# A change to a kernel

A Trainium2 kernel in raw Bass. Each change is traced through the code before it is run; then its result is given, and at the end why.

## The inputs

From the reference program:

~~~python
kernel_name = 'mk_conv_preact_d2_conv_nchw128_fa776f'
_drawn_inputs = setup_inputs
def setup_inputs(seed: int = 0):
    np.random.seed(seed)
    _w = jnp.asarray
    def _rec_inputs():
        import jax
        import jax.numpy as jnp
        _gk = jax.random.key(seed)
        x = -0.0003929 + 0.9999 * jax.random.normal(jax.random.fold_in(_gk, 1), (8, 128, 128, 128), jnp.float32)
        return x
    x = _rec_inputs()
    def _L0_conv_setup():
        import jax, jax.numpy as jnp
        import numpy as np
        HEADS = 4
        DIM_HEAD = 32
        DIM = 128
        HIDDEN = HEADS * DIM_HEAD
        key = jax.random.key(seed)
        k1, k2, k3, k4 = jax.random.split(key, 4)
        B, C, H, W = (8, DIM, 128, 128)
        x = jax.random.normal(k1, (B, C, H, W), dtype=jnp.float32)
        w_qkv = jax.random.normal(k2, (3 * HIDDEN, DIM), dtype=jnp.float32) * (1.0 / np.sqrt(DIM))
        w_out = jax.random.normal(k3, (DIM, HIDDEN), dtype=jnp.float32) * (1.0 / np.sqrt(HIDDEN))
        b_out = jax.random.normal(k4, (DIM,), dtype=jnp.float32) * 0.01
        return {'x': x, 'w_qkv': w_qkv, 'w_out': w_out, 'b_out': b_out}
    _L0_conv_all = _L0_conv_setup()
    _L0_conv_in = {k: v for k, v in _L0_conv_all.items() if k in ('w_qkv', 'w_out', 'b_out', )}
    del _L0_conv_all
    def _L1_conv_setup():
        import jax, jax.numpy as jnp
        import numpy as np
        K = 3
        OUT = 128
        PAD = K // 2
        key = jax.random.key(seed)
        k1, k2 = jax.random.split(key)
        x = jax.random.normal(k1, (32, 128, 56, 56), dtype=jnp.float32)
        weight = jax.random.normal(k2, (K * K * OUT, 128), dtype=jnp.float32) * 0.05
        return {'x': x, 'weight': weight}
    _L1_conv_all = _L1_conv_setup()
    _L1_conv_in = {k: v for k, v in _L1_conv_all.items() if k in ('weight', )}
    del _L1_conv_all
    return {
        "x": x,
        "L0_conv_w_qkv": _L0_conv_in["w_qkv"],
        "L0_conv_w_out": _L0_conv_in["w_out"],
        "L0_conv_b_out": _L0_conv_in["b_out"],
        "L1_conv_weight": _L1_conv_in["weight"],
    }
def setup_inputs(seed=0):
    import zlib
    import numpy as np
    out = dict(_drawn_inputs(seed))
    spreads = {}
    factors = {'L0_conv_b_out': 6.295}
    for name, (base, spread) in spreads.items():
        noise = np.random.default_rng([zlib.crc32(name.encode()), seed]).standard_normal(out[name].shape)
        drawn = base * np.exp(spread * noise) if base else spread * noise
        out[name] = jnp.asarray(drawn.astype(out[name].dtype))
    for name, factor in factors.items():
        out[name] = (out[name] * factor).astype(out[name].dtype)
    return out
~~~

## The kernel

This version passes the check below. Parts that the changes do not touch are left out, as marked.

~~~python
from contextlib import ExitStack
import numpy as np
import concourse.bass as bass
import concourse.mybir as mybir
IMAGES, CH, HEIGHT, WIDTH = 8, 128, 128, 128
PIXELS = HEIGHT * WIDTH
GROUPS = 32
HEADS = 4
KSIZE = 3
EPS = 1e-5
HUGE = 3.0e38
HALF = 512
BLOCK = 2 * HALF
BLOCKS = PIXELS // BLOCK
HALVES = 2 * BLOCKS
ALL_BLOCKS = IMAGES * BLOCKS
SUB = HALF // 128
# ... lines 18 to 24 stand in the diff
QUADS = TILE_ROWS // 4
UNITS = 6
PAIRS = UNITS // 2
CONV_BANKS = 3
PADDED = WIDTH + 2
COLUMNS = (0, 2, 1)
CENTRE = slice((KSIZE - 1) * CH, KSIZE * CH)
# ... lines 32 to 34 left out
P1, P2 = 2.0, 4.0
FAR = 1.0 / (2.0 * P2 * (P2 - 1.0))
NEAR = 1.0 / (2.0 * (1.0 - P2))
TAPS = ((FAR, P1 * FAR, P2 * FAR), (FAR, -P1 * FAR, P2 * FAR), (NEAR, NEAR, NEAR), (NEAR, -NEAR, NEAR),
# ... lines 39 to 53 stand in the diff
    return t >= LAST_TILE and 2 * pair in NATIVE_UNITS
def unit_events(k):
    t, i = divmod(k, UNITS)
    ahead = t + 1 < ALL_TILES
    first, last = t % TILES == 0, t % TILES == TILES - 1
    out = [("unit", k)]
    split_last = not native_pair(t, 2)
    if i == 0:
        out += [("high", t, 2)] if t and split_last else []
        out += [] if first else [("edge", t - 1)]
        out += [("differences", t + 1)] if ahead else []
    elif i == 1:
        out += [("take_far", t)]
        out += [] if first else [("send", t - 1)]
        out += [("low", t, 2)] if t and split_last else []
        out += [("far", t + 1)] if ahead else []
    elif i == 2:
        out += [("far_sums", t)]
# ... lines 72 to 78 stand in the diff
        out += [("near_sums", t)]
        out += [("row_end", t)] if first else []
# ... lines 81 to 87 stand in the diff
              9: [("near", 0), ("low", 0, 0)], 10: [("ends", 0), ("load_tile", 2), ("high", 0, 1)],
              11: [("low", 0, 1), ("high", 0, 2)], 12: [("low", 0, 2)]}
def moment_events(q, b):
    if b == 0:
        q, b = q - 1, BLOCKS
    if q < 0 or (q == 0 and b == HEAD_BLOCKS):
        return []
    return [(what, q, n) for n, group in enumerate(groups_of(q)) if group[-1] == b - 1 for what in ("cov", "add_cov")]
def compose_events(p, units):
    out = [("compose", p, u) for u in units]
# ... lines 98 to 103 stand in the diff
    for b in range(BLOCKS):
# ... lines 105 to 110 stand in the diff
        out.append(("load", b + RING))
        for _ in range(0 if b > 11 else 2 if b % 3 == 2 else 1):
# ... lines 113 to 118 stand in the diff
    out = []
    p = q - 1
    def chain(n):
        out.extend([("chain", p, n), ("fold", p, n + 1)])
    if q == IMAGES:
        units = iter(range(UNITS_PER_BLOCK * (q * BLOCKS - BLOCKS - LAG), UNITS * ALL_TILES))
        out += moment_events(q, 0) + [("second", p)]
        for n in range(CHAIN):
            chain(n)
            out.extend(unit_events(next(units)))
            out += [("root", p)] if n == 7 else []
        out += compose_events(p, (0, 1, 2)) + compose_events(p, (3, 4, 5))
        for k in units:
            out.extend(unit_events(k))
# ... lines 133 to 139 stand in the diff
        chained, composes = b < LAG, b == LAG
        def work(n):
            out.extend(unit_events(first_unit + n) if first_unit >= 0 else [])
# ... lines 143 to 149 left out
        if q + 1 < IMAGES:
# ... lines 151 to 154 left out
        out += [("second", p)] if b == 0 else []
        if composes:
            out.extend(compose_events(p, (3, 4, 5)))
        out += [("turn", s, 1)]
# ... lines 159 to 164 stand in the diff
            work(0)
# ... lines 166 to 186 stand in the diff
    ALU, ACT = mybir.AluOpType, mybir.ActivationFunctionType
    ctx = ExitStack()
    with ctx:
# ... lines 190 to 193 left out
        def sem(name):
            return ctx.enter_context(nc.semaphore(name))
        x_ring = sb("x_ring", [CH, RING, BLOCK])
# ... lines 197 to 201 left out
        points = sb("points", [CH, UNITS, QUADS, WIDTH])
# ... lines 203 to 213 left out
        far_sum = sb("far_sum", [CH, QUADS, 4, WIDTH])
        stage = sb("stage", [CH, 2, QUADS, 4, WIDTH])
        e_block = sb("e_block", [CH, 2, BLOCK])
        et = sb("et", [128, 2, 2, SUB, CH])
        xt = sb("xt", [128, 2, 2 * SUB, GRAM])
        x_parts = sb("x_parts", [128, 2, 2 * SUB, 2, CH], f32r)
        gram = sb("gram", [CH, GRAM])
        cov = sb("cov", [CH, 2 * CH])
        neg_max = sb("neg_max", [CH, 5])
        alpha = sb("alpha", [CH, 4])
        wk_raw = sb("wk_raw", [CH, CH])
        wk_now = sb("wk_now", [CH, CH])
        wv_sb = sb("wv_sb", [CH, CH])
        wq_sb = sb("wq_sb", [CH, CH])
        wo_sb = sb("wo_sb", [CH, CH])
        ident = sb("ident", [CH, CH])
        gmat = sb("gmat", [CH, CH])
        mask = sb("mask", [CH, CH])
# ... lines 232 to 235 left out
        second = sb("second", [CH, CH])
        form = sb("form", [CH, CH])
        moments = sb("moments", [CH, 2])
# ... lines 239 to 255 left out
        b_sb = sb("b_sb", [CH, 1])
# ... lines 257 to 275 left out
        key_ps = wide_ps[:, 0:2, :].rearrange("c h n -> c (h n)")
        xt_ps, et_ps = wide_ps[:, 2, :], wide_ps[:, 3, :]
# ... lines 278 to 287 stand in the diff
        head_turned = sem("head_turned")
        head_moved = sem("head_moved")
        head_summed = sem("head_summed")
        weights_step = sem("weights_step")
        first_stats = sem("first_stats")
# ... lines 293 to 312 left out
        xt_ready = sem("xt_ready")
# ... lines 314 to 317 left out
        part_low_ready = sem("part_low_ready")
        cov_done = sem("cov_done")
        cov_added = sem("cov_added")
        second_ready = sem("second_ready")
# ... lines 322 to 346 left out
        row_fixed = sem("row_fixed")
        far_summed = sem("far_summed")
        near_summed = sem("near_summed")
        origin_added = sem("origin_added")
# ... lines 351 to 356 stand in the diff
            return ap.rearrange("c (t w) -> c t w", w=WIDTH)
        scratch = stage.rearrange("c s t r w -> c (s t r w)")
        def taps_of(n):
            return scratch[:, n * KSIZE * CH:(n + 1) * KSIZE * CH]
        def pair_of(buf, pair):
            return buf[:, 2 * pair:2 * pair + 2].rearrange("c u t w -> c (u t) w")
# ... lines 363 to 370 stand in the diff
            p, r = divmod(t, TILES)
            return image[p, :, r * TILE_ROWS * WIDTH:(r + 1) * TILE_ROWS * WIDTH]
        def windows_split(t, pair):
            if t < LAST_TILE:
                return PAIRS * t + pair + 1
            split = [n for n in range(PAIRS) if not native_pair(t, n)]
            return PAIRS * LAST_TILE + len(split) * (t - LAST_TILE) + split.index(pair) + 1
        def weights_made(p, u):
            if p + 1 < IMAGES:
# ... lines 380 to 382 left out
            return weights_low, UNITS * p + sum(1 for n in range(u + 1) if n not in NATIVE_UNITS)
# ... lines 384 to 388 left out
        def first_place(n):
            kind, m = FIRST_PLACES[n]
            if kind == "ring":
# ... lines 392 to 404 stand in the diff
        block = ctx.enter_context(nc.Block())
        @block.sync
        def _(sp):
            def load_block(s):
                q, b = divmod(s, BLOCKS)
                sp.dma_start(x_ring[:, s % RING, :], x[q, :, b * BLOCK:(b + 1) * BLOCK]).then_inc(ring_loaded[s % RING], 16)
            def load_pair(n):
                q, b = divmod(n, BLOCKS)
                sp.dma_start(x_pair[:, n % 2, :], x[1 + q, :, b * BLOCK:(b + 1) * BLOCK]).then_inc(pair_loaded[n % 2], 16)
            def load_tile(t):
                p, r = divmod(t, TILES)
                top, bottom = r == 0, r == TILES - 1
                low, high = (1 if top else 0), (TILE_ROWS + 1 if bottom else TILE_ROWS + 2)
                begin = (r * TILE_ROWS - 1 + low) * WIDTH
                sp.dma_start(x_tile[:, t % 2, low:high, :].rearrange("c r w -> c (r w)"),
                             x[p, :, begin:begin + (high - low) * WIDTH]).then_inc(tile_loaded[t % 2], 16)
                if top:
                    sp.dma_start(x_tile[:, t % 2, 0, :], zeros[:, :]).then_inc(tile_loaded[t % 2], 16)
# ... lines 423 to 432 stand in the diff
            sp.wait_ge(constants_set, CONSTANTS)
            sp.wait_ge(head_turned, 2 * HEAD_BLOCKS)
            for q in range(IMAGES + 1):
                for what, *at in step_events(q):
                    if what == "load":
                        if at[0] < ALL_BLOCKS:
                            sp.wait_ge(xt_done, 2 * (at[0] - RING) + 2)
                            load_block(at[0])
                    elif what == "load_stat":
                        if at[0] < BLOCKS * (IMAGES - 1):
                            sp.wait_ge(stat_done[at[0] % 2], at[0] // 2)
                            load_pair(at[0])
                    elif what == "load_tile":
                        t = at[0]
                        if t < ALL_TILES:
# ... lines 448 to 459 stand in the diff
                pe.matmul(ps_out, w_hi, m_hi, start=start, stop=False)
                pe.matmul(ps_out, w_hi, m_lo, start=False, stop=False)
                return pe.matmul(ps_out, w_lo, m_hi, start=False, stop=stop)
            def compose(p, u):
# ... lines 464 to 466 left out
                elif p:
                    pe.wait_ge((near_summed, origin_added, edge_added)[u], TILES * p)
                bank = conv_ps[:, u % CONV_BANKS, :]
                if u < WITH_CENTRE:
                    pe.matmul(bank[:, 0:2 * CH], a_dev[:, :], base[:, u, 0:2 * CH], start=True, stop=True)
                    last = pe.matmul(bank[:, 2 * CH:3 * CH], a_dev[:, :], wc_made[:, u, :], start=True, stop=True)
                else:
                    last = pe.matmul(bank[:, 0:3 * CH], a_dev[:, :], base[:, u, :], start=True, stop=True)
                last.then_inc(composed, 1)
            def unit(k):
                t, i = divmod(k, UNITS)
                p = t // TILES
                native = native_pair(t, i // 2)
# ... lines 480 to 498 left out
                for c in range(KSIZE):
                    w, dx = slice(c * CH, (c + 1) * CH), COLUMNS[c]
                    if native:
                        last = pe.matmul(rows(conv_ps[:, k % CONV_BANKS, :]), native_weights(i)[:, w],
                                         native_window(t, i)[:, :, dx:dx + WIDTH], start=(c == 0), stop=(c == KSIZE - 1))
                        continue
                    last = three(rows(conv_ps[:, k % CONV_BANKS, :]), wc_hi[:, i, w], wc_lo[:, i, w],
                                 win_hi[:, i, :, dx:dx + WIDTH], win_lo[:, i, :, dx:dx + WIDTH], c == 0, c == KSIZE - 1)
                last.then_inc(unit_done, 1)
            def key(s):
# ... lines 509 to 513 left out
                for h in range(2):
                    last = pe.matmul(key_ps[:, h * HALF:(h + 1) * HALF], wk_now[:, :],
                                     x_ring[:, s % RING, h * HALF:(h + 1) * HALF], start=True, stop=True)
                last.then_inc(key_done, 1)
            def turn(s, h):
# ... lines 519 to 521 left out
                for i in range(SUB):
                    last = pe.transpose(xt_ps[:, i * 128:(i + 1) * 128],
                                        x_ring[:, s % RING, h * HALF + i * 128:h * HALF + (i + 1) * 128], ident[:, :])
                last.then_inc(xt_done, 1)
# ... lines 526 to 528 left out
                for i in range(SUB):
                    last = pe.transpose(et_ps[:, i * 128:(i + 1) * 128],
                                        e_block[:, s % 2, h * HALF + i * 128:h * HALF + (i + 1) * 128], ident[:, :])
                last.then_inc(et_done, 1)
            def gram_product(s):
                q, b = divmod(s, BLOCKS)
                if s:
                    pe.wait_ge(gram_added, s)
                    pe.wait_ge(cov_added, moments_before(q, b))
# ... lines 538 to 541 left out
                if q + 1 < IMAGES and b == (13 if q else 12):
# ... lines 543 to 545 left out
                for h in range(2):
                    pe.wait_ge(xt_ready, 2 * s + h + 1)
                    pe.wait_ge(et_ready, 2 * s + h + 1)
                    for i in range(SUB):
                        last = pe.matmul(gram_ps[:, 0:GRAM], et[:, s % 2, h, i, :], xt[:, s % 2, SUB * h + i, :],
                                         start=(h == 0 and i == 0), stop=(h == 1 and i == SUB - 1))
# ... lines 552 to 558 stand in the diff
                pe.wait_ge(cov_added, groups_until(q) + n)
                if follower == BLOCKS and q + 1 < IMAGES:
                    pe.wait_ge(chain_in, CHAIN * q + 2)
                elif follower == 14 and q and q + 1 < IMAGES:
                    pe.wait_ge(var_eps_ready, q + 2)
                elif follower <= LAG:
                    pe.wait_ge(*(None, (chain_in, CHAIN * (q - 1) + 5), (chain_in, CHAIN * (q - 1) + 8),
# ... lines 566 to 582 stand in the diff
            def chain(p, n):
                pe.wait_ge(chain_in, CHAIN * p + n + 1)
                if p + 1 == IMAGES:
                    pe.wait_ge(cov_added, groups_until(IMAGES))
                elif n % 3 == 1:
                    pe.wait_ge(cov_added, moments_before(p + 1, n // 3))
                elif n % 3 == 2:
                    pe.wait_ge(gram_added, BLOCKS * (p + 1) + n // 3 + 1)
                if n == 0:
                    last = pe.transpose(mat_ps, gram[:, 1:GRAM], ident[:, :])
                elif n == 1:
                    last = pe.matmul(mat_ps, wv_sb[:, :], chain_sb[:, :], start=True, stop=True)
                elif n == 2:
                    last = pe.matmul(mat_ps, chain_sb[:, :], wo_sb[:, :], start=True, stop=True)
                elif n == 3:
                    last = pe.matmul(mat_ps, wq_sb[:, :], chain_sb[:, :], start=True, stop=True)
                elif n == 4:
                    pe.transpose(mat_ps, a_full[:, :], ident[:, :])
                    last = pe.matmul(vec_ps[:, MEANS:MEANS + 2], a_full[:, :], means[:, p % 2, :], start=True, stop=True)
                elif n == 5:
                    last = column(GROUP, gmat[:, :], x1_means[:, :])
                elif n == 6:
                    pe.wait_ge(second_ready, p + 1)
                    last = pe.matmul(mat_ps, a_full[:, :], second[:, :], start=True, stop=True)
                elif n == 7:
                    last = column(VAR1, gmat[:, :], square_mean[:, :])
                else:
                    for g, u in enumerate((2, 4, 5)):
                        for c in range(KSIZE):
                            centre = u < WITH_CENTRE and c == KSIZE - 1
                            last = column(TAP_SUMS + KSIZE * g + c, wc_made[:, u, :] if centre else base[:, u, c * CH:(c + 1) * CH],
                                          offset_dev[:, :])
                last.then_inc(chain_out, 1)
            def step(q):
                for what, *at in step_events(q):
# ... lines 618 to 631 left out
                    elif what == "mean":
                        pe.wait_ge(moments_ready, at[0] + 1)
                        pe.wait_ge(gram_added, BLOCKS * (at[0] - 1) + (12 if at[0] == 1 else 13))
                        pe.wait_ge(cov_added, moments_before(at[0] - 1, 12))
                        column(MEAN, gmat[:, :], moments[:, 0:1]).then_inc(mean_done, 1)
                    elif what == "variance":
                        pe.wait_ge(var_in_ready, at[0] + 1)
                        pe.wait_ge(gram_added, BLOCKS * (at[0] - 1) + (13 if at[0] == 1 else 14))
                        pe.wait_ge(cov_added, moments_before(at[0] - 1, 13))
                        column(VAR, gmat[:, :], var_in[:, :]).then_inc(var_done, 1)
            def head_turn(n):
                pe.wait_ge(*first_signal(n))
                for h in range(2):
                    if n:
                        pe.wait_ge(head_moved, 2 * (n - 1) + h + 1)
                    for i in range(SUB):
                        last = pe.transpose(head_banks[h][:, i * 128:(i + 1) * 128],
                                            first_place(n)[:, h * HALF + i * 128:h * HALF + (i + 1) * 128], ident[:, :])
                    last.then_inc(head_turned, 1)
            def head_moments(n):
                pe.wait_ge(head_moved, 2 * n + 2)
                for i in range(2 * SUB):
# ... lines 654 to 665 stand in the diff
            pe.wait_ge(var_in_ready, 1)
            column(VAR, gmat[:, :], var_in[:, :]).then_inc(var_done, 1)
            key(0)
            for q in range(IMAGES + 1):
# ... lines 670 to 680 stand in the diff
                for h in range(2):
                    act.wait_ge(head_turned, 2 * n + h + 1)
                    act.activation(xt[:, n % 2, SUB * h:SUB * (h + 1), 1:GRAM], head_banks[h].rearrange("n (s c) -> n s c", c=CH),
                                   ACT.Identity).then_inc(head_moved, 1)
            act.wait_ge(constants_set, CONSTANTS)
            def exp_block(s):
                b = s % BLOCKS
                act.wait_ge(max_ready, s + 1)
                act.activation(e_block[:, s % 2, :], key_ps, ACT.Exp, bias=neg_max[:, b % 4:b % 4 + 1],
# ... lines 690 to 693 left out
            def evict(s, h):
                n = 2 * s + h
                if s < 2:
# ... lines 697 to 706 stand in the diff
                               ACT.Identity).then_inc(xt_ready, 1)
                act.wait_ge(et_done, n + 1)
                act.activation(et[:, s % 2, h, :, :], et_ps.rearrange("n (s c) -> n s c", c=CH), ACT.Identity).then_inc(et_ready, 1)
# ... lines 710 to 719 stand in the diff
                if j == 0:
                    act.wait_ge(pivot_ready, i - 1)
# ... lines 722 to 727 left out
            def high(t, pair):
                if t:
                    act.wait_ge(unit_done, UNITS * (t - 1) + 2 * pair + 2)
                act.wait_ge(points_ready, PAIRS * t + pair + 1)
                act.activation(inner(pair_of(win_hi, pair)), pair_of(points, pair), ACT.Identity).then_inc(win_hi_ready, 1)
# ... lines 733 to 736 left out
            def take_far(t):
                act.wait_ge(unit_done, UNITS * t + 1)
                if t:
                    act.wait_ge(far_summed, t)
                act.activation(far_sb[:, :], conv_ps[:, 0, :], ACT.Identity)
                act.activation(far2_sb[:, :], conv_ps[:, 0, :], ACT.Identity, scale=P1).then_inc(far_taken, 1)
            def take_near(t):
# ... lines 744 to 750 left out
            def row_end(t):
# ... lines 752 to 755 left out
            def step(q):
                for what, *at in step_events(q):
# ... lines 758 to 768 left out
                    elif what == "weights_high":
                        p, u = at
                        act.wait_ge(composed, UNITS * p + u + 1)
                        made = wc_hi[:, u, :]
                        if p + 1 == IMAGES and u in NATIVE_UNITS:
                            made = native_weights(u)
# ... lines 775 to 788 left out
        def _(dve):
            def then(signal, value, instruction):
                instruction.then_inc(signal, 1)
                dve.wait_ge(signal, value)
# ... lines 793 to 852 left out
            def take_deviation(i):
                dve.wait_ge(mean_done, i + 1)
                group = vec_ps[:, MEAN:MEAN + 1]
# ... lines 856 to 861 left out
            def take_eps(i):
                dve.wait_ge(var_done, i + 1)
                dve.tensor_scalar(var_eps[:, :], vec_ps[:, VAR:VAR + 1], EPS, None, ALU.add).then_inc(var_eps_ready, 1)
            def scale_key(i):
# ... lines 866 to 868 left out
                dve.tensor_scalar(wk_now[:, :], wk_raw[:, :], rstd[:, i % 2:i % 2 + 1], -1.0, ALU.mult,
                                  ALU.mult).then_inc(wk_ready, 1)
            def running_max(s):
# ... lines 872 to 876 left out
                dve.tensor_scalar(e_block[:, s % 2, :], key_ps, 1.0, neg_max[:, before:before + 1],
                                  ALU.mult, ALU.min, accum_out=neg_max[:, b % 4:b % 4 + 1]).then_inc(max_ready, 1)
            def add_gram(s):
                q, b = divmod(s, BLOCKS)
                dve.wait_ge(gram_done, s + 1)
                if b == 0:
                    dve.tensor_copy(gram[:, :], gram_ps[:, 0:GRAM]).then_inc(gram_added, 1)
# ... lines 884 to 886 left out
                dve.scalar_tensor_tensor(out=gram[:, :], in0=gram[:, :], scalar=alpha[:, b % 4:b % 4 + 1],
                                         in1=gram_ps[:, 0:GRAM], op0=ALU.mult, op1=ALU.add).then_inc(gram_added, 1)
            def part_low(s):
                dve.wait_ge(part_high_ready, splits(s))
# ... lines 891 to 918 stand in the diff
                now = p % 2
                mean, scale = means[:, now, 0:1], rstd[:, now:now + 1]
                if n:
                    dve.wait_ge(chain_out, CHAIN * p + n)
                if n == 0:
                    dve.wait_ge(gram_added, BLOCKS * (p + 1))
                    then(denom_ready, p + 1, dve.reciprocal(denom_inv[:, :], gram[:, 0:1]))
                    dve.tensor_scalar(gram[:, 1:GRAM], gram[:, 1:GRAM], denom_inv[:, 0:1], None, ALU.mult).then_inc(chain_in, 1)
                elif n == 1:
                    dve.tensor_scalar(chain_sb[:, :], mat_ps, mean, scale, ALU.subtract, ALU.mult).then_inc(chain_in, 1)
                elif n == 2:
                    dve.tensor_tensor(chain_sb[:, :], mat_ps, mask[:, :], ALU.mult).then_inc(chain_in, 1)
                elif n == 3:
                    dve.tensor_copy(chain_sb[:, :], mat_ps).then_inc(chain_in, 1)
                elif n == 4:
                    dve.scalar_tensor_tensor(out=a_full[:, :], in0=mat_ps, scalar=scale, in1=ident[:, :],
                                             op0=ALU.mult, op1=ALU.add).then_inc(chain_in, 1)
# ... lines 936 to 942 left out
                elif n == 6:
                    group = vec_ps[:, GROUP:GROUP + 1]
# ... lines 945 to 963 left out
            def root(p):
# ... lines 965 to 979 left out
            def far(t):
                dve.wait_ge(differences_ready, t + 1)
                made = [points[:, u] for u in range(2)]
                if native_pair(t, 0):
                    window_free(t, 0)
                    made = [native_window(t, u)[:, :, 1:1 + WIDTH] for u in range(2)]
# ... lines 986 to 997 left out
            def ends(t):
                dve.wait_ge(outer_ready, t + 1)
                made = points[:, 4:6]
                if native_pair(t, 2):
                    window_free(t, 2)
                    made = native_win[:, t % 2, 2:4, :, 1:1 + WIDTH]
                dve.scalar_tensor_tensor(out=made, in0=diffs[:, 0:2], scalar=P2, in1=diffs[:, 2:4],
                                         op0=ALU.mult, op1=ALU.subtract).then_inc(points_ready, 1)
            def low(t, pair):
                dve.wait_ge(win_hi_ready, windows_split(t, pair))
                dve.tensor_tensor(inner(pair_of(win_lo, pair)), pair_of(points, pair),
                                  inner(pair_of(win_hi, pair)).bitcast(f32), ALU.subtract).then_inc(win_lo_ready, 1)
            def far_sums(t):
                dve.wait_ge(unit_done, UNITS * t + 2)
                dve.wait_ge(far_taken, t + 1)
                if t:
                    dve.wait_ge(far_stored, 16 * t)
                product = rows(conv_ps[:, 1, :])
                dve.tensor_tensor(far_sum[:, :, 0], rows(far_sb[:, :]), product, ALU.add)
                dve.scalar_tensor_tensor(out=far_sum[:, :, 1], in0=product, scalar=-P1, in1=rows(far2_sb[:, :]),
                                         op0=ALU.mult, op1=ALU.add).then_inc(far_summed, 1)
            def near_sums(t):
                dve.wait_ge(unit_done, UNITS * t + 4)
                dve.wait_ge(near_taken, t + 1)
                if t >= 2:
                    dve.wait_ge(stage_added[t % 2], 16 * (t // 2))
                product = rows(conv_ps[:, 0, :])
                dve.tensor_tensor(stage[:, t % 2, :, 2], rows(near_sb[:, :]), product, ALU.add)
                dve.tensor_tensor(stage[:, t % 2, :, 1], rows(near_sb[:, :]), product, ALU.subtract).then_inc(near_summed, 1)
            def origin(t):
# ... lines 1028 to 1030 left out
                    dve.wait_ge(row_fixed, 2 * (t // TILES) + 1)
                dve.tensor_tensor(stage[:, t % 2, :, 0], stage[:, t % 2, :, 2], rows(conv_ps[:, 1, :]),
                                  ALU.add).then_inc(origin_added, 1)
            def edge(t):
                dve.wait_ge(unit_done, UNITS * t + 6)
                dve.wait_ge(near_summed, t + 1)
                if t % TILES == TILES - 1:
# ... lines 1038 to 1047 stand in the diff
                    if what in tile_work:
                        tile_work[what](*at)
                    elif what == "stat":
                        if at[0] == 1 or at[1] % 2:
                            statistics(*at)
                    elif what == "weights_low":
                        p, u = at
                        if p + 1 == IMAGES and u in NATIVE_UNITS:
# ... lines 1056 to 1059 left out
            for n in range(BLOCKS):
# ... lines 1061 to 1064 left out
                    ins = dve.bn_stats(x_stats[:, 6 * j:6 * j + 6], first_place(n)[:, h * HALF:(h + 1) * HALF])
                ins.then_inc(first_stats, 1)
# ... lines 1067 to 1073 stand in the diff
            running_max(0)
            for q in range(IMAGES + 1):
                step(q)
        @block.gpsimd
        def _(pool):
# ... lines 1079 to 1081 left out
            pool.memset(xt[:, :, :, 0:1], 1.0).then_inc(constants_set, 1)
# ... lines 1083 to 1144 left out
~~~

## The check

Each version is built for the chip and then run in the instruction-level simulator with its race detector on. The run must end, and the outputs must be finite and agree with the reference within bounds. A version can fail by a data race, a semaphore race, a deadlock, NaN or inf, wrong values, a read of memory that it has not written, or a refusal by the build. The simulator fills memory that was never written with NaN and refuses most reads of bytes that still belong to an earlier tile.

## Change 1, to the kernel above

~~~diff
--- before.py
+++ after.py
@@ -18,7 +18,7 @@
 GRAM = 1 + CH
 RING = 4
 FIRST_PLACES = tuple([("ring", n) for n in range(4)] + [("points", n) for n in range(3)] + [("tiles", n) for n in range(4)]
-                     + [("pair", n) for n in range(2)] + [("points", n) for n in range(3)])
+                     + [("pair", n) for n in range(2)] + [("e_block", n) for n in range(2)] + [("et", 0)])
 TILE_ROWS = 16
 TILES = HEIGHT // TILE_ROWS
 ALL_TILES = IMAGES * TILES
@@ -39,15 +39,14 @@
         (1.0 / P2, 0.0, 0.0), (0.0, 0.0, 1.0))
 WITH_CENTRE = 4
 MOMENT_GROUPS = tuple((b, b + 1) for b in range(0, BLOCKS, 2))
-NATIVE_BLOCKS = 0
-HEAD_BLOCKS = 11
-FIRST_GROUPS = (tuple(range(HEAD_BLOCKS)),) + tuple((b,) for b in range(HEAD_BLOCKS, BLOCKS))
+HEAD_BLOCKS = 8
+FIRST_GROUPS = (tuple(range(HEAD_BLOCKS)),) + MOMENT_GROUPS[HEAD_BLOCKS // 2:]
 def groups_of(q):
     return MOMENT_GROUPS if q else FIRST_GROUPS
 def groups_until(q):
     return sum(len(groups_of(i)) for i in range(q))
-def moments_native(q, b):
-    return q == 0 or b < NATIVE_BLOCKS
+def in_head(q, b):
+    return q == 0 and b < HEAD_BLOCKS
 LAST_TILE = ALL_TILES - TILES
 NATIVE_UNITS = (0, 1)
 def native_pair(t, pair):
@@ -72,7 +71,7 @@
         out += [("high", t + 1, 0)] if ahead and not native_pair(t + 1, 0) else []
         out += [("weighted", t + 1)] if ahead else []
     elif i == 3:
-        out += [("take_near", t), ("far_rows", t)]
+        out += [("take_near", t)] + ([("far_rows", t)] if t < ALL_TILES - 1 else [])
         out += [("low", t + 1, 0)] if ahead and not native_pair(t + 1, 0) else []
         out += [("near", t + 1)] if ahead else []
     elif i == 4:
@@ -81,7 +80,10 @@
         out += [("high", t + 1, 1), ("outer", t + 1)] if ahead else []
     else:
         out += [("origin", t)]
-        out += [("row_end", t), ("edge", t), ("send", t)] if last else []
+        if t == ALL_TILES - 1:
+            out += [("first_rows", t), ("row_end", t), ("edge", t), ("last_row", t)]
+        elif last:
+            out += [("row_end", t), ("edge", t), ("send", t)]
         out += [("low", t + 1, 1), ("ends", t + 1), ("load_tile", t + 3)] if ahead else []
     return out
 FIRST_TILE = {6: [("differences", 0)], 7: [("far", 0), ("outer", 0)], 8: [("weighted", 0), ("high", 0, 0)],
@@ -98,6 +100,9 @@
     for u in units:
         out += [("weights_high", p, u), ("weights_low", p, u)]
     return out
+def stat_events(q, b):
+    i, j = (q + 1, b + 4) if b < 12 else (q + 2, b - 12)
+    return [("stat", i, j), ("load_stat", BLOCKS * (i - 1) + j + 2)] if i < IMAGES else []
 def first_step_events():
     out = [("load_tile", 0), ("load_tile", 1)]
     pending = iter(range(BLOCKS))
@@ -105,6 +110,7 @@
         out += [("key", b + 1), ("turn", b, 0), ("max", b + 1), ("evict", b, 0), ("exp", b + 1)]
         out += [("gram", b - 1), ("add_gram", b - 1)] if b else [("add_cov", 0, 0)]
         out += [("turn", b, 1), ("evict", b, 1)]
+        out += [] if b < HEAD_BLOCKS else [("split", b)]
         out += moment_events(0, b) if b else []
         out += {12: [("mean", 1), ("deviation", 1)], 13: [("variance", 1), ("eps", 1)], 14: [("scale_key", 1)]}.get(b, [])
         out += [("prepare", b - 1)] if 1 <= b < 6 else []
@@ -113,6 +119,8 @@
             j = next(pending)
             out += [("stat", 1, j), ("load_stat", j + 2)]
         out += [("moments", 1)] if b == 11 else []
+        out += [("pivot", 2)] if b == 12 else []
+        out += stat_events(0, b) if b > 11 else []
         out += FIRST_TILE.get(b, [])
     return out + [("gram", BLOCKS - 1), ("add_gram", BLOCKS - 1), ("fold", 0, 0)]
 def step_events(q):
@@ -133,7 +141,6 @@
         return out
     if q == 0:
         return first_step_events()
-    pending = iter(range(BLOCKS))
     for b in range(BLOCKS):
         s = BLOCKS * q + b
         first_unit = UNITS_PER_BLOCK * (s - BLOCKS - LAG)
@@ -159,6 +166,9 @@
         if chained:
             chain(3 * b + 1)
         out += [("max", s + 1)] if s + 1 < ALL_BLOCKS else []
+        if b == 12 and q + 1 < IMAGES:
+            out += [("moments", q + 1)]
+            out += [("pivot", q + 2)] if q + 2 < IMAGES else []
         out += [("scale_key", q + 1)] if q + 1 < IMAGES and b == 14 else []
         out += [("evict", s, 1)]
         if composes:
@@ -166,21 +176,14 @@
         work(1)
         out += [("gram", s)]
         out += [("exp", s + 1)] if s + 1 < ALL_BLOCKS else []
-        out += [] if moments_native(q, b) else [("split", s)]
         out += [("root", p)] if chained and b == LAG - 1 else []
-        out += [("add_gram", s)]
+        out += [("add_gram", s), ("split", s)]
         out += [("fold", q, 0)] if b == BLOCKS - 1 else []
         work(2)
         if chained:
             chain(3 * b + 2)
         out.append(("load", s + RING))
-        if q + 1 < IMAGES:
-            out += [("pivot", q + 1)] if b == 0 else []
-            for _ in range(0 if b > 11 else 2 if b % 3 == 2 else 1):
-                j = next(pending)
-                out += [("stat", q + 1, j), ("load_stat", BLOCKS * q + j + 2)]
-            out += [("moments", q + 1)] if b == 12 else []
-    assert next(pending, None) is None or q + 1 == IMAGES
+        out += stat_events(q, b)
     return out
 def build(nc, x, w_key, w_value, w_query, w_out, b_out, w_top, w_middle, w_bottom, identity, group_mean, head_mask, out):
     f32, f32r = mybir.dt.float32, mybir.dt.float32r
@@ -278,10 +281,11 @@
         head_banks, head_cov_ps = (xt_ps, et_ps), conv_ps[:, 0, 0:CH]
         mat_ps, cov_ps, vec_ps = gram_ps[:, 0:CH], gram_ps[:, 2 * CH:4 * CH], gram_ps[:, 192:192 + 32]
         MEANS, GROUP, VAR1, TAP_SUMS, MEAN, VAR = 0, 2, 3, 4, 13, 14
+        ident_loaded = sem("ident_loaded")
         weights_loaded = sem("weights_loaded")
         conv_weights_loaded = sem("conv_weights_loaded")
         constants_set = sem("constants_set")
-        first_loaded = [sem(f"first_loaded{n}") for n in range(9)]
+        first_loaded = [sem(f"first_loaded{n}") for n in range(BLOCKS - RING)]
         ring_loaded = [sem(f"ring_loaded{n}") for n in range(RING)]
         pair_loaded = [sem(f"pair_loaded{n}") for n in range(2)]
         tile_loaded = [sem(f"tile_loaded{n}") for n in range(2)]
@@ -351,6 +355,8 @@
         edge_added = sem("edge_added")
         far_rows_made = sem("far_rows_made")
         far_stored = sem("far_stored")
+        last_rows_made = sem("last_rows_made")
+        last_stored = sem("last_stored")
         stage_added = [sem(f"stage_added{n}") for n in range(2)]
         CONSTANTS = 10
         def rows(ap):
@@ -363,8 +369,7 @@
         def inner(buf):
             return buf[:, :, 1:1 + WIDTH]
         def splits(s):
-            q, b = divmod(s, BLOCKS)
-            return (BLOCKS - NATIVE_BLOCKS) * (q - 1) + b - NATIVE_BLOCKS + 1
+            return s - HEAD_BLOCKS + 1
         def moments_before(q, b):
             return groups_until(q) + sum(1 for group in groups_of(q) if group[-1] < max(b, HEAD_BLOCKS if q == 0 else 0))
         def rows_of(image, t):
@@ -392,13 +397,15 @@
                 return x_ring[:, m, :]
             if kind == "pair":
                 return x_pair[:, m, :]
+            if kind == "e_block":
+                return e_block[:, m, :]
+            if kind == "et":
+                return et.rearrange("c b h s n -> c (b h s n)")[:, 0:BLOCK]
             whole = points.rearrange("c u t w -> c (u t w)") if kind == "points" else x_tile.rearrange("c b r w -> c (b r w)")
             return whole[:, m * BLOCK:(m + 1) * BLOCK]
         def first_signal(n):
             kind, m = FIRST_PLACES[n]
-            if kind == "ring":
-                return ring_loaded[m], 16
-            return first_loaded[m + {"points": 0, "tiles": 3, "pair": 7}[kind]], 32 if n > 12 else 16
+            return ring_loaded[m] if kind == "ring" else first_loaded[n - RING], 16
         def tile_value(t):
             p, r = divmod(t, TILES)
             return 16 * ((TILES // 2 + 1) * p + r // 2 + 1 + (1 if r % 2 == 0 or r == TILES - 1 else 0))
@@ -423,10 +430,9 @@
                 if bottom:
                     sp.dma_start(x_tile[:, t % 2, TILE_ROWS + 1, :], zeros[:, :]).then_inc(tile_loaded[t % 2], 16)
             for n in range(BLOCKS):
-                if n > 12:
-                    sp.wait_ge(first_stats, n - 8)
-                    sp.wait_ge(head_turned, 2 * (n - 8))
                 sp.dma_start(first_place(n), x[0, :, n * BLOCK:(n + 1) * BLOCK]).then_inc(first_signal(n)[0], 16)
+            for n, src in enumerate((w_top, w_middle, w_bottom)):
+                sp.dma_start(taps_of(n), src).then_inc(conv_weights_loaded, 16)
             for n in range(2):
                 sp.wait_ge(first_stats, 12 + n)
                 load_pair(n)
@@ -448,12 +454,18 @@
                             if t >= 2:
                                 sp.wait_ge(points_ready, PAIRS * (t - 1))
                             load_tile(t)
+                    elif what in ("first_rows", "last_row"):
+                        made = slice(0, 3) if what == "first_rows" else slice(3, 4)
+                        sp.wait_ge(last_rows_made, 1 if what == "first_rows" else 2)
+                        sp.dma_start(rows_of(out, at[0]).rearrange("c (t r w) -> c t r w", r=4, w=WIDTH)[:, :, made],
+                                     stage[:, at[0] % 2, :, made]).then_inc(last_stored, 16)
                     elif what == "far_rows":
                         sp.wait_ge(far_rows_made, at[0] + 1)
                         sp.dma_start(rows_of(out, at[0]), far_sum.rearrange("c t r w -> c (t r w)")).then_inc(far_stored, 16)
-            sp.wait_ge(far_stored, 16 * ALL_TILES)
+            sp.wait_ge(far_stored, 16 * (ALL_TILES - 1))
             for n in range(2):
-                sp.wait_ge(stage_added[n], 16 * (ALL_TILES // 2))
+                sp.wait_ge(stage_added[n], 16 * (ALL_TILES // 2 - n))
+            sp.wait_ge(last_stored, 16 * 2)
         @block.tensor
         def _(pe):
             def three(ps_out, w_hi, w_lo, m_hi, m_lo, start, stop):
@@ -552,7 +564,6 @@
                 last.then_inc(gram_done, 1)
             def moment_product(q, n):
                 group = groups_of(q)[n]
-                native = moments_native(q, group[0])
                 last_block = BLOCKS * q + group[-1]
                 follower = group[-1] + 1
                 pe.wait_ge(gram_added, last_block + 1)
@@ -566,17 +577,11 @@
                                  (tap_sums_ready, q))[follower])
                 for b in group:
                     s = BLOCKS * q + b
-                    if native:
-                        pe.wait_ge(xt_ready, 2 * s + 2)
-                    else:
-                        pe.wait_ge(part_low_ready, splits(s))
+                    pe.wait_ge(part_low_ready, splits(s))
                     for i in range(2 * SUB):
                         start, stop = b == group[0] and i == 0, b == group[-1] and i == 2 * SUB - 1
-                        if native:
-                            last = pe.matmul(cov_ps[:, 0:CH], xt[:, s % 2, i, 1:GRAM], xt[:, s % 2, i, 1:GRAM], start=start, stop=stop)
-                        else:
-                            last = pe.matmul(cov_ps, x_parts[:, s % 2, i, 0, :],
-                                             x_parts[:, s % 2, i, :, :].rearrange("n k c -> n (k c)"), start=start, stop=stop)
+                        last = pe.matmul(cov_ps, x_parts[:, s % 2, i, 0, :],
+                                         x_parts[:, s % 2, i, :, :].rearrange("n k c -> n (k c)"), start=start, stop=stop)
                 last.then_inc(cov_done, 1)
             def column(n, w, source):
                 return pe.matmul(vec_ps[:, n:n + 1], w, source, start=True, stop=True)
@@ -654,12 +659,13 @@
                     last = pe.matmul(head_cov_ps, xt[:, n % 2, i, 1:GRAM], xt[:, n % 2, i, 1:GRAM],
                                      start=(n == 0 and i == 0), stop=(n == HEAD_BLOCKS - 1 and i == 2 * SUB - 1))
                 last.then_inc(cov_done if n == HEAD_BLOCKS - 1 else head_summed, 1)
-            pe.wait_ge(weights_loaded, 16 * 8)
+            pe.wait_ge(ident_loaded, 16)
             for n in range(HEAD_BLOCKS):
                 head_turn(n)
                 if n:
                     head_moments(n - 1)
             head_moments(HEAD_BLOCKS - 1)
+            pe.wait_ge(weights_loaded, 16 * 7)
             pe.wait_ge(constants_set, CONSTANTS)
             pe.wait_ge(moments_ready, 1)
             column(MEAN, gmat[:, :], moments[:, 0:1]).then_inc(mean_done, 1)
@@ -670,11 +676,10 @@
                 step(q)
         @block.scalar
         def _(act):
-            for dst, src in ((ident, identity), (gmat, group_mean), (mask, head_mask), (wk_raw, w_key), (wv_sb, w_value),
-                             (wq_sb, w_query), (wo_sb, w_out), (b_sb, b_out)):
+            act.dma_start(ident[:, :], identity).then_inc(ident_loaded, 16)
+            for dst, src in ((gmat, group_mean), (b_sb, b_out), (wk_raw, w_key), (mask, head_mask), (wv_sb, w_value),
+                             (wq_sb, w_query), (wo_sb, w_out)):
                 act.dma_start(dst[:, :], src).then_inc(weights_loaded, 16)
-            for n, src in enumerate((w_top, w_middle, w_bottom)):
-                act.dma_start(taps_of(n), src).then_inc(conv_weights_loaded, 16)
             for n in range(HEAD_BLOCKS):
                 if n >= 2:
                     act.wait_ge(head_summed, n - 1)
@@ -697,10 +702,7 @@
                     act.wait_ge(cov_done, 1)
                 else:
                     act.wait_ge(gram_done, s - 1)
-                    q, b = divmod(s - 2, BLOCKS)
-                    if moments_native(q, b):
-                        act.wait_ge(cov_done, moments_before(q, b + 1))
-                    else:
+                    if not in_head(*divmod(s - 2, BLOCKS)):
                         act.wait_ge(part_low_ready, splits(s - 2))
                 act.wait_ge(xt_done, n + 1)
                 act.activation(xt[:, s % 2, SUB * h:SUB * (h + 1), 1:GRAM], xt_ps.rearrange("n (s c) -> n s c", c=CH),
@@ -710,10 +712,7 @@
             def part_high(s):
                 act.wait_ge(xt_ready, 2 * s + 2)
                 q, b = divmod(s, BLOCKS)
-                if b >= NATIVE_BLOCKS + 2:
-                    act.wait_ge(cov_done, groups_until(q) + 1 + max(n for n, group in enumerate(MOMENT_GROUPS) if group[-1] < b - 1 or b - 2 in group))
-                else:
-                    act.wait_ge(cov_done, groups_until(q))
+                act.wait_ge(cov_done, groups_until(q) + sum(1 for group in groups_of(q) if group[0] <= b - 2))
                 act.activation(x_parts[:, s % 2, :, 0, :], xt[:, s % 2, :, 1:GRAM], ACT.Identity).then_inc(part_high_ready, 1)
             def statistics(i, j):
                 n = (BLOCKS * (i - 1) + j) // 2
@@ -891,28 +890,21 @@
                 dve.tensor_tensor(x_parts[:, s % 2, :, 1, :], xt[:, s % 2, :, 1:GRAM],
                                   x_parts[:, s % 2, :, 0, :].bitcast(f32), ALU.subtract).then_inc(part_low_ready, 1)
             def add_moments(q, n):
-                native = moments_native(q, groups_of(q)[n][0])
                 dve.wait_ge(cov_done, groups_until(q) + n + 1)
                 if q == 0 and n == 0:
                     dve.tensor_copy(cov[:, 0:CH], head_cov_ps).then_inc(cov_added, 1)
                     return
                 if n == 0:
-                    wide = CH if native else 2 * CH
-                    dve.tensor_copy(cov[:, 0:wide], cov_ps[:, 0:wide]).then_inc(cov_added, 1)
+                    dve.tensor_copy(cov[:, :], cov_ps).then_inc(cov_added, 1)
                     return
                 dve.wait_ge(cov_added, groups_until(q) + n)
-                if native:
-                    dve.tensor_tensor(cov[:, 0:CH], cov[:, 0:CH], cov_ps[:, 0:CH], ALU.add).then_inc(cov_added, 1)
-                elif n == NATIVE_BLOCKS:
+                if q == 0 and n == 1:
                     dve.tensor_tensor(cov[:, 0:CH], cov[:, 0:CH], cov_ps[:, 0:CH], ALU.add)
                     dve.tensor_copy(cov[:, CH:2 * CH], cov_ps[:, CH:2 * CH]).then_inc(cov_added, 1)
-                else:
-                    dve.tensor_tensor(cov[:, :], cov[:, :], cov_ps, ALU.add).then_inc(cov_added, 1)
+                    return
+                dve.tensor_tensor(cov[:, :], cov[:, :], cov_ps, ALU.add).then_inc(cov_added, 1)
             def take_second(p):
                 dve.wait_ge(cov_added, groups_until(p + 1))
-                if p == 0:
-                    then(second_ready, 1, dve.tensor_copy(second[:, :], cov[:, 0:CH]))
-                    return
                 then(second_ready, p + 1, dve.scalar_tensor_tensor(out=second[:, :], in0=cov[:, CH:2 * CH], scalar=2.0, in1=cov[:, 0:CH],
                                                                    op0=ALU.mult, op1=ALU.add))
             def fold(p, n):
@@ -1038,10 +1030,20 @@
                     dve.wait_ge(row_fixed, 2 * (t // TILES) + 2)
                 dve.tensor_tensor(stage[:, t % 2, :, 3], stage[:, t % 2, :, 1], rows(conv_ps[:, 2, :]),
                                   ALU.add).then_inc(edge_added, 1)
+            def first_rows(t):
+                dve.wait_ge(far_summed, t + 1)
+                dve.wait_ge(origin_added, t + 1)
+                dve.tensor_tensor(stage[:, t % 2, :, 0:2], stage[:, t % 2, :, 0:2], far_sum[:, :, 0:2], ALU.add)
+                dve.scalar_tensor_tensor(out=stage[:, t % 2, :, 2], in0=far_sum[:, :, 0], scalar=P2,
+                                         in1=stage[:, t % 2, :, 2], op0=ALU.mult, op1=ALU.add).then_inc(last_rows_made, 1)
+            def last_row(t):
+                dve.wait_ge(edge_added, t + 1)
+                dve.scalar_tensor_tensor(out=stage[:, t % 2, :, 3], in0=far_sum[:, :, 1], scalar=P2,
+                                         in1=stage[:, t % 2, :, 3], op0=ALU.mult, op1=ALU.add).then_inc(last_rows_made, 1)
             def step(q):
                 tile_work = {"differences": differences, "far": far, "weighted": weigh, "near": near, "ends": ends, "low": low,
                              "far_sums": far_sums, "near_sums": near_sums, "origin": origin, "edge": edge,
-                             "fold": fold, "root": root, "max": running_max, "add_gram": add_gram,
+                             "first_rows": first_rows, "last_row": last_row, "fold": fold, "root": root, "max": running_max, "add_gram": add_gram,
                              "add_cov": add_moments, "split": part_low, "second": take_second, "pivot": pivot, "moments": take_moments,
                              "deviation": take_deviation, "eps": take_eps, "scale_key": scale_key, "prepare": prepare_weights}
                 for what, *at in step_events(q):
@@ -1067,7 +1069,8 @@
             dve.wait_ge(first_stats, BLOCKS)
             take_moments(0)
             dve.wait_ge(constants_set, CONSTANTS)
-            dve.wait_ge(weights_loaded, 16 * 8)
+            dve.wait_ge(ident_loaded, 16)
+            dve.wait_ge(weights_loaded, 16 * 7)
             take_deviation(0)
             take_eps(0)
             scale_key(0)
~~~

### Trace

1. The hunks in order.
 - `FIRST_PLACES`: blocks 13, 14 move to `e_block`, 15 to `et`.
 - `HEAD_BLOCKS` 11→8; pair groups follow; `in_head` replaces `moments_native`.
 - `unit_events`: the last tile drops `far_rows` and `send`, gains `first_rows`, `last_row`.
 - `stat_events`, pivot, moments and split are re-placed in the event lists.
 - Semaphores: `ident_loaded`, `last_rows_made`, `last_stored`, a longer `first_loaded`.
 - `splits`, `first_place`, `first_signal` are rewritten.
 - SP: tap loads move here; two direct stores; new final counts.
 - PE: one moment form; `ident_loaded` wait.
 - ACT: weight DMA order; `evict` and `part_high` waits.
 - DVE: `add_moments`, `take_second`, and new `first_rows`, `last_row`.

2. First places. `e_block[:, m, :]` has 1024 columns, and `et` flattened has 2·2·4·128 = 2048, so `[:, 0:BLOCK]` is `et[:, 0]`. Could a new writer reach them before block 13–15 statistics are read? DVE passes `dve.wait_ge(first_stats, BLOCKS)` before `running_max(0)` writes `e_block`. ACT's first `et` write waits on `et_done`, downstream of that maximum and its exp. `first_loaded` has 16 − 4 = 12 entries, indices 0..11 for n = 4..15, each one DMA of 16. This closes.

3. Reuse by other loads. Head turns now cover n = 0..7, and `head_turned` reaches 16, the value SP awaits. `load_pair(0)` waits `first_stats` 12, so block 11 is read; `load_pair(1)` waits 13. Tiles (n = 7..10) are covered by the same waits, which precede `load_tile` on SP.

4. Weights. ACT posts `ident_loaded` 16 and seven DMAs on `weights_loaded`, 112. PE and DVE await 16·7. Taps issued from SP still give `conv_weights_loaded` 48. Each wait takes the complete sum, which the Trainium skill requires for DMA completions. Any further waiter on `weights_loaded` is in unprinted lines.

5. Can the moment groups of image 0 hang? Groups are (0..7), (8,9), (10,11), (12,13), (14,15). `splits(8)` = 1. `part_high(8)` and `part_high(9)` need `cov_done` 1 (head). `part_high(10)` needs 1 + 1 = 2, the product of (8,9). At b = 10 the ACT list reaches split(10) after `evict(10,1)`; PE reaches `cov(0,1)` after `turn(10,1)`, needing `gram_added` 10 (DVE's `add_gram(9)`, earlier than split(10)), `cov_added` 1 and `part_low_ready` 1 and 2. None needs split(10), so it runs. At b = 12, `part_high(12)` needs 3 = product of (10,11), met likewise. `evict(10)` awaits `part_low_ready` 1, given at b = 8.

6. `gram_ps` holds gram, mat, vec and cov columns in one bank, so engine overlap matters. `gram_product(10)` waits `cov_added` `moments_before(0,10)` = 2, added at b = 10. Mean at b = 12 waits `moments_before(0,12)` = 3, and `add_cov(0,2)` stands before it in the list. Variance at 13 waits 3. These close. Image 1: `part_high(16)` needs 5 and `part_high(18)` needs 6, the product of blocks (0,1), issued at b = 2.

7. `cov` contents. For q = 0, n = 0 writes columns 0:128; n = 1 adds those and copies 128:256, so `take_second(0)` reads written bytes. Head products are whole fp32 and later ones split; the sum high·high + 2·high·low fits both.

8. Statistics schedule. Image 1 consumes 16 entries through b = 11. `stat_events(0,12)` gives image 2, j = 0; b = 15 gives j = 3; q = 1, b = 0..11 gives j = 4..15. Loads run 18, 19, … without a gap. For ACT at image 3, j = 0, `pivot_ready` ≥ 2 comes from pivot(3), placed after moments(2) on DVE, which protects the sums. The body of `pivot` is left out.

9. Final counts. `far_rows` is issued for t = 0..62: 16·63. Sends on parity 1 end at t = 61: 31, matching `ALL_TILES // 2 - n`; parity 0 has 32. `near_sums(63)` awaits 16·31, met. `last_stored` receives 2·16. No hang.

10. Last tile, values. `near_sums(63)` leaves stage 2 = near sum and stage 1 = near difference; `origin` sets stage 0 = stage 2 + unit 4. `first_rows` then does `stage[:, t % 2, :, 0:2]` += `far_sum[:, :, 0:2]`: row 0 is final, and stage 1 becomes near difference + far1. Row 2 becomes P2·far0 + near sum, correct.

11. Does anything read stage 1 afterwards expecting the bare difference? The event order is `("first_rows", t), ("row_end", t), ("edge", t), ("last_row", t)`, and DVE dispatches in that order. `edge` computes `dve.tensor_tensor(stage[:, t % 2, :, 3], stage[:, t % 2, :, 1], rows(conv_ps[:, 2, :]), ALU.add)`. For t = 63 stage 3 is therefore near difference + far1 + unit 5. `last_row` adds `far_sum[:, :, 1]` times P2 = 4, so row 3 carries 5·far1.

12. Which factor is right? Points are ±1 and ±2: row 1 takes 2·(far difference) and row 3 takes 8·(far difference), a ratio of 4 = P2. Rows 0 and 2 use the same ratio. Could `row_end` cancel the extra far1? `edge` awaits its `row_fixed` count before reading bank 2. The `row_end` body is left out, but it is unchanged and also serves tiles without `first_rows`, where no extra term exists. So every fourth row of the last tile, four rows of image 7 in all channels, is off by far1, a term comparable with the output.

13. Memory order there: the first store awaits `last_rows_made` 1 and reads rows 0..2; `edge` and `last_row` write row 3 only, stored after 2. No race and no unwritten read; every value is finite.

14. Forecast: counts and orders traced above close, while step 11 is certain on every schedule. The run should end with finite but wrong values in the last tile's fourth rows.

Verdict before the run: it gives wrong values (chance of passing: 6 in 100).

### Result

The version failed with a data race.

~~~text
RaceCondition: Single-core race (core 0)
READ(stage) without proper synchronization with prior op WRITE(stage) which is DVE instruction #2017, but this READ is only synchronized with DVE instructions through #2016.
Prior Instruction I-20382 : DVE TensorTensor wait:S[origin_added]>=64 out=[dt.float32@stage_set+2048:[[4096, 128], [512, 4], [1, 256]]] in=[dt.float32@stage_set+2048:[[4096, 128], [512, 4], [1, 256]], dt.float32@far_sum_set:[[2048, 128], [512, 4], [1, 256]]] op=AluOpType.add 
Current Instruction I-20387 : DVE TensorTensor wait:S[row_fixed]>=16 out=[dt.float32@stage_set+2432:[[4096, 128], [512, 4], [1, 128]]] in=[dt.float32@stage_set+2176:[[4096, 128], [512, 4], [1, 128]], dt.float32@conv_ps_set+1024:[[1536, 128], [1, 512]]] op=AluOpType.add  update:S[edge_added]++1
~~~

## Trying a fix

Step 11 found this read: #2017 (I-20382) is the rows 0:2 add in `first_rows`, and I-20387 is `edge`, which the waits that DVE has passed by then, `row_fixed` 16 included, order only through #2016. `edge` must wait for `last_rows_made`, and `last_row` must add `P2 - 1.0` times far1; this keeps the early three-row store.

~~~diff
--- before.py
+++ after.py
@@ -1025,4 +1025,6 @@
                                   ALU.add).then_inc(origin_added, 1)
             def edge(t):
+                if t == ALL_TILES - 1:
+                    dve.wait_ge(last_rows_made, 1)
                 dve.wait_ge(unit_done, UNITS * t + 6)
                 dve.wait_ge(near_summed, t + 1)
@@ -1039,5 +1041,5 @@
             def last_row(t):
                 dve.wait_ge(edge_added, t + 1)
-                dve.scalar_tensor_tensor(out=stage[:, t % 2, :, 3], in0=far_sum[:, :, 1], scalar=P2,
+                dve.scalar_tensor_tensor(out=stage[:, t % 2, :, 3], in0=far_sum[:, :, 1], scalar=P2 - 1.0,
                                          in1=stage[:, t % 2, :, 3], op0=ALU.mult, op1=ALU.add).then_inc(last_rows_made, 1)
             def step(q):
~~~

The second instruction of `first_rows` raises `last_rows_made` to 1 after I-20382, and `edge` follows it in DVE order, so the wait closes the race and cannot hang. Row 3 becomes difference + far1 + unit 5 + 3·far1, which is the required 4·far1. No count changes. The remaining risk is a fault in the rescheduled statistics or moments that shows only in the compared values, or a hazard between the three-row store and the row 3 writes. Chance of passing: 88 in 100.

The patched version passed the check.

The run confirms that the patched version has no race left that the check finds and that its outputs agree with the reference; it was not run on a chip. The patch cures both faults, the missing order and the fifth far1. No run tested either hunk alone. It gives up only the freedom of the last tile's `edge` to start before `first_rows` completes, and the three-row store still comes first.

## Why change 1 failed

The rule that decides the case comes from the message and from the Trainium skill's page on VectorE: queue order on VectorE does not make an earlier write visible to a later read; here `edge` needed a wait or an explicit drain behind the write. Before the change no `first_rows` rewrote row 1, and `near_summed` covered its writer.

The second fault is one of arithmetic: a term already added to a row that `edge` adds into row 3 must be taken off the factor added later, so `P2` becomes `P2 - 1.0`.

Harm on a chip from the race alone is unsettled. The skill measured stale reads between consecutive DVE ops and none with one op between. Here the `scalar_tensor_tensor` on row 2 stands between. That is a measurement of other cases, not a guarantee. Where `edge` does read the new row 1, the value fault spoils a chip's output too (not run).

The trace in hindsight. Step 11 quoted the very read that races, but treated "DVE dispatches in that order" as enough for `edge` to see the new row 1. Step 13 then said "No race", having compared only the stores with the writes. The waits printed in `edge` were not matched against the writer in `first_rows`, whose `last_rows_made` was awaited only by SP. The kernel's own `then` helper and `dve.wait_ge(edge_added, t + 1)` in `last_row` show that DVE dependences carry waits here. Step 14 inherits the error: it says that the traced orders close and forecasts a run that ends with wrong values. It also calls step 11 "certain on every schedule", which is false, since an `edge` that reads the old row 1 would leave row 3 with the right 4 times far1.

The value fault of steps 11 and 12 stands in program order, and the patched version does not have it. No run of the failing version shows those values, because the race came first.

To carry over. When an added write changes a buffer that a later instruction on the same DVE queue reads, check that a semaphore wait, directly or through a chain of waits, or an explicit drain orders the reader after that write's completion, and recompute what the reader now receives.
